# A change to a kernel

A Trainium2 kernel in raw Bass. Each change is traced through the code before it is run; then its result is given, and at the end why.

## The inputs

The reference program's inputs, by name, type and shape:

~~~text
x: float32 [50000, 256]
src: int32 [12500]
dst: int32 [12500]
L0_gnn_W: float32 [256, 64]
L0_gnn_Wl: float32 [4, 64]
L0_gnn_Wr: float32 [4, 64]
L0_gnn_b: float32 [64]
L0_mix_w_norm1: float32 [256]
L0_mix_w_qkv: float32 [256, 768]
L0_mix_w_out: float32 [256, 256]
L0_mix_b_out: float32 [256]
L0_mix_w_norm2: float32 [256]
L0_ffn_attention_mask: float32 [8, 1, 1, 64]
L0_ffn_wr: float32 [256, 1]
L0_ffn_br: float32 [1]
L0_ffn_w1: float32 [256, 1024]
L0_ffn_b1: float32 [1024]
L0_ffn_w2: float32 [1024, 256]
L0_ffn_b2: float32 [256]
~~~

## The kernel

This version passes the check below. Parts that the changes do not touch are left out, as marked.

~~~python
from contextlib import ExitStack, contextmanager
import concourse.bass as bass
from concourse import mybir
ALU = mybir.AluOpType
ACT = mybir.ActivationFunctionType
AX = mybir.AxisListType
F32 = mybir.dt.float32
F16 = mybir.dt.float16
F32R = mybir.dt.float32r
I32 = mybir.dt.int32
P = 128
LN_EPS = 1e-5
RMS_EPS = 1e-6
# ... lines 14 to 16 left out
class At:
    def __init__(self, n, buf, turn, mod=2):
        self.n, self.buf, self.turn, self.mod = n, buf, turn, mod
    def __add__(self, k):
        return At(self.n + k, (self.buf + k) % self.mod, self.turn + (self.buf + k) // self.mod, self.mod)
    def inside(self, lo, hi):
        return not isinstance(self.n, int) or lo <= self.n < hi
    @property
    def pair(self):
        return At(self.n, self.buf % 2, self.turn * (self.mod // 2) + self.buf // 2)
def at_step(n, mod=2):
    return At(n, n % mod, n // mod, mod)
def run_steps(eng, body, peeled, loop_end, end, mod=2):
    run_plan(eng, body, ((False, 0, peeled), (True, peeled, loop_end), (False, loop_end, end)), mod)
def run_plan(eng, body, plan, mod=2):
    for looped, lo, hi in plan:
        if looped:
            assert lo % mod == 0 and hi % mod == 0
            with eng.Fori(lo // mod, hi // mod) as i:
                for k in range(mod):
                    body(At(mod * i + k if k else mod * i, k, i, mod))
        else:
            for n in range(lo, hi):
                body(at_step(n, mod))
def gps_layer(nc, x, src, dst, gnn_W, gnn_Wl, gnn_Wr, gnn_b, w_norm1, w_qkv, w_out, b_out, w_norm2,
              wr, br, w1, b1, w2, b2, out):
    N, D = x.shape
    E = src.shape[0]
    OD = gnn_W.shape[1]
    GH = gnn_Wl.shape[0]
# ... lines 47 to 49 left out
    T = 4
    ROWS = T * P
    NG = -(-N // ROWS)
# ... lines 53 to 55 left out
    EP, EC = 125, 100
    assert EP * EC == E and SEEN_P * T == SEEN and NG % 2 == 0
    PADN = 400 * P
    MSG = GH * OD + GH
    TP, TC = 125, 400
# ... lines 61 to 70 left out
    acc_d = nc.dram_tensor("gnn_acc", (PADN, MSG), F32, kind="Internal").ap()
    gnn_d = nc.dram_tensor("gnn_rows", (PADN, D), F32, kind="Internal").ap()
    aux_d = nc.dram_tensor("aux_rows", (N, 4), F32, kind="Internal").ap()
    wt_d = nc.dram_tensor("router_rows", (N, 1), F32, kind="Internal").ap()
    with ExitStack() as whole:
# ... lines 76 to 78 left out
        def sem(name):
            held.append(nc.alloc_semaphore(name=name))
            return held[-1]
        def wait_apart(eng, signal, value):
            eng.wait_ge(signal, value)
            if not isinstance(value, int):
                eng.sem_inc(passed[0], 1)
# ... lines 86 to 96 left out
        before = keep("before", [P, P])
        after = keep("after", [P, P])
# ... lines 99 to 114 left out
        scale_a = keep("scale_a", [P, NG * T])
        back_a = keep("back_a", [P, NG * T])
        rw_a = keep("rw_a", [P, 4])
        wD = keep("wD", [P, KB, OD + GH])
        wS = keep("wS", [P, KB, GH])
        halfneg = keep("halfneg", [P, 8])
        early = whole.enter_context(ExitStack())
        zero = early.enter_context(nc.sbuf_tensor("zero", [P, 8 * MSG], F32))
        ebrow = early.enter_context(nc.sbuf_tensor("ebrow", [P, 8 * GH, OD], F32))
        with phase() as ph:
            def sb(name, shape, dt=F32):
                return ph.enter_context(nc.sbuf_tensor(name, shape, dt))
            gw = sb("gw", [P, KB, OD])
            wlr = sb("wlr", [2 * GH, OD])
            wlrT = sb("wlrT", [OD, 2 * GH])
# ... lines 130 to 152 left out
            with nc.Block() as block:
                @block.sync
                def _(sp):
                    loads = 0
                    with nc.allow_non_contiguous_dma(reason="a few small weight columns"):
                        for dst_ap, src_ap in (
                            (gw[:], gnn_W.rearrange("(k p) n -> p k n", p=P)),
                            (wlr[0:GH, :], gnn_Wl), (wlr[GH:2 * GH, :], gnn_Wr),
# ... lines 161 to 189 left out
                def _(dve):
# ... lines 191 to 195 left out
                    dve.memset(halfneg[:], -0.5)
# ... lines 197 to 217 left out
                    dve.tensor_copy(ebrow[:], eb[:].unsqueeze(1).to_broadcast([P, 8 * GH, OD])).then_inc(eb_rows, 1)
                    dve.wait_ge(fold_t, 1)
                    dve.tensor_copy(gwT[:], pT[0:OD, 0:KB * P].rearrange("p (k n) -> p k n", k=KB)).then_inc(fold_c, 1)
                    dve.tensor_copy(wlrT[:], pT[0:OD, KB * P:KB * P + 2 * GH]).then_inc(fold_c, 1)
                    dve.tensor_copy(wD[:, :, 0:OD], gw[:]).then_inc(fold_d, 1)
                    dve.wait_ge(fold_m, 1)
                    pv = pW[:, 0:KB * 2 * GH].rearrange("p (k n) -> p k n", k=KB)
                    dve.tensor_copy(wS[:], pv[:, :, 0:GH]).then_inc(fold_d, 1)
                    dve.tensor_copy(wD[:, :, OD:OD + GH], pv[:, :, GH:2 * GH]).then_inc(fold_d, 1)
# ... lines 227 to 231 left out
                def _(pe):
# ... lines 233 to 236 left out
                    pe.transpose(pT[0:OD, KB * P:KB * P + 2 * GH], wlr[:], ident[0:2 * GH, 0:2 * GH]).then_inc(fold_t, 1)
                    pe.wait_ge(fold_c, 2)
                    for k in range(KB):
                        last = pe.matmul(pW[:, 2 * GH * k:2 * GH * (k + 1)], gwT[:, k, :], wlrT[:], start=True, stop=True)
                    last.then_inc(fold_m, 1)
        A_STEPS, B_STEPS = (24, 74), (76, 96)
        A_PER, B_PER = 2, 5
        assert (A_STEPS[1] - A_STEPS[0]) * A_PER == EC and (B_STEPS[1] - B_STEPS[0]) * B_PER == EC
        PLAN = ((False, 0, 2), (True, 2, 24), (False, 24, 26), (True, 26, 72), (False, 72, 78), (True, 78, 94),
                (False, 94, NG + 1))
        with phase() as ph:
            def sb(name, shape, dt=F32):
                return ph.enter_context(nc.sbuf_tensor(name, shape, dt))
            def two(name, shape, dt=F32):
# ... lines 251 to 257 stand in the diff
            norm, normT = two("norm", [P, 2, D]), two("normT", [P, 2 * KB, P])
# ... lines 259 to 268 stand in the diff
            pK = ph.enter_context(nc.psum_tensor("p1K", [P, T, D], F32))
            pGm = [ph.enter_context(nc.psum_tensor(f"p1G{m}", [P, 512], F32)) for m in range(KB)]
            pE = ph.enter_context(nc.psum_tensor("pE", [P, 2 * KB * P], F32))
            pF = ph.enter_context(nc.psum_tensor("pF", [P, 512], F32))
            pX = pF[:, 0:OD + GH]
            pS = pF[:, OD + GH:OD + GH + P]
            pM = pF[:, OD + GH + P:OD + GH + P + MSG]
            idx_init, idx_load, idx_float = sem("index_blank"), sem("index_loaded"), sem("index_float")
            ix_goal = sem("target_columns_ready")
            ix_col, ix_col2, ix_col3 = sem("edge_columns_ready"), sem("sum_columns_ready"), sem("goal_columns_ready")
            got = [sem(f"ends_gathered{u}") for u in range(2)]
            e_stat, e_aggr, e_veps, e_rstd = sem("ends_stats"), sem("ends_aggregated"), sem("ends_var_eps"), sem("ends_rstd")
            normed, e_turned, e_copied = sem("ends_normed"), sem("ends_turned"), sem("ends_copied")
            filled, spread, eq = sem("shared_bank_filled"), sem("own_spread"), sem("same_ready")
            counted, clipped, gap = sem("earlier_counted"), sem("earlier_clipped"), sem("dump_gap")
            target, target_i = sem("target_float"), sem("target_ready")
# ... lines 285 to 296 stand in the diff
            k_rdy, k_exp, k_min, k_elu, k_mask = sem("k_ready"), sem("k_exp_ready"), sem("k_min_ready"), sem("k_elu_ready"), sem("k_seen_rows_cleared")
            gram, g_copy, g_turn, gT_rdy = sem("gram_added"), sem("gram_copied"), sem("gram_turned"), sem("gramT_copied")
            kv_rdy, kv_m, m_rdy, m_copy = sem("kvT_ready"), sem("kvT_masked"), sem("mix_ready"), sem("mix_copied")
# ... lines 300 to 318 stand in the diff
            with nc.Block() as block:
                @block.sync
                def _(sp):
                    wait_apart(sp, idx_init, 3)
                    for t, a in ((i_dst, dst), (i_src, src), (i_own, src)):
                        sp.dma_start(t[0:EP, :], a.rearrange("(p c) -> p c", c=EC)).then_inc(idx_load, 16)
                    za = acc_d.rearrange("r c -> (r c)").rearrange("(g p c) -> g p c", p=P, c=8 * MSG)
                    ga = gnn_d.rearrange("(g p j) d -> g p (j d)", p=P, j=8)
                    def step(g, part):
                        if g.inside(0, NG):
                            if not first(g, 2):
                                wait_apart(sp, scaled_x, T * (g.n - 1))
                            sp.dma_start(xin[g.buf][:].rearrange("p j d -> p (j d)"), group_rows(x, g, D))\
                              .then_inc(x_in[g.buf], 16)
                        if part == "Z" or (part is None and g.n < A_STEPS[0]):
# ... lines 334 to 339 left out
                        elif part == "A" or (part is None and g.n < A_STEPS[1]):
                            sp.dma_start(ga[g.n - A_STEPS[0]], ebrow[:].rearrange("p a b -> p (a b)")).then_inc(prefilled, 16)
                    go(sp, step)
                @block.gpsimd
                def _(pool):
                    pool.iota(i_own[:], pattern=[[0, EC]], base=N, channel_multiplier=1).then_inc(idx_init, 1)
                    pool.iota(i_dst[:], pattern=[[0, EC]], base=0, channel_multiplier=0).then_inc(idx_init, 1)
                    pool.iota(i_src[:], pattern=[[0, EC]], base=0, channel_multiplier=0).then_inc(idx_init, 1)
                    pool.iota(i_dump[:], pattern=[[0, 1]], base=N, channel_multiplier=1).then_inc(idx_init, 1)
                    pool.wait_ge(idx_load, 48)
                    def scales(g):
                        u = g.buf
# ... lines 352 to 373 stand in the diff
                        if not first(c, 2):
                            wait_apart(pool, normed, 2 * (c.n - 1))
                        for side, idx in enumerate((i_dst, i_src)):
                            pool.tensor_copy(pair[c.buf][:, side:side + 1], idx[:, bass.ds(c.n, 1)]).then_inc(ix_col, 1)
                        wait_apart(pool, ix_col, 2 * (c.n + 1))
                        for side in range(2):
                            pool.indirect_dma_start(
                                out=ends[c.buf][:, side, :], out_offset=None, in_=x,
                                in_offset=bass.IndirectOffsetOnAxis(ap=pair[c.buf][:, side:side + 1], axis=0)
                            ).then_inc(got[c.buf], 16)
                    def end_scale(c):
                        wait_apart(pool, e_aggr, 2 * (c.n + 1))
                        if not first(c, 2):
                            wait_apart(pool, normed, 2 * (c.n - 1))
                        pool.tensor_scalar(ers[c.buf][:], emv[c.buf][:, :, 1], LN_EPS, 1.0, ALU.add, ALU.mult)\
                            .then_inc(e_veps, 1)
                        pool.wait_ge(e_veps, c.n + 1)
                        pool.tensor_tensor(ers[c.buf][:], ers[c.buf][:], halfneg[:, 0:2], ALU.pow).then_inc(e_rstd, 1)
                    def add_sums(c):
                        wait_apart(pool, target_i, c.n + 1)
                        if not first(c, 2):
                            wait_apart(pool, added, 16 * (c.n - 1))
                        pool.tensor_copy(goal[c.buf][:], i_acc[:, bass.ds(c.n, 1)]).then_inc(ix_goal, 1)
                        wait_apart(pool, ix_goal, c.n + 1)
                        if first(c):
                            pool.wait_ge(cleared, 16 * (PADN // (8 * P)))
                        else:
                            wait_apart(pool, added, 16 * c.n)
                        wait_apart(pool, tot_ready, c.n + 1)
                        pool.indirect_dma_start(
# ... lines 404 to 435 stand in the diff
                    scales(At(1, 1, 0))
                    def step(g, part):
                        slots_b = b_slots(g, part)
                        for c in a_slots(g, part):
                            if first(c) and c.n == 0:
                                gather(At(0, 0, 0))
                                gather(At(1, 1, 0))
                                end_scale(At(0, 0, 0))
                            if (c + 2).inside(0, EC):
                                gather(c + 2)
                            if (c + 1).inside(0, EC):
                                end_scale(c + 1)
                            if (c + -2).inside(0, EC):
# ... lines 449 to 456 left out
                    pool.wait_ge(placed, 16 * EC)
                @block.vector
                def _(dve):
# ... lines 460 to 466 left out
                    def stats(g):
                        u = g.buf
                        dve.wait_ge(x_in[u], 16 * (g.turn + 1))
                        if not first(g, 2):
                            dve.wait_ge(mm_s, g.n - 1)
                            dve.wait_ge(vs, g.n - 1)
                            dve.wait_ge(v_e, g.n - 1)
                        for j in range(T):
                            dve.bn_stats(st[u][:, j, :], xin[u][:, j, :]).then_inc(stat, 1)
                        for j in range(T):
                            wait_apart(dve, stat, T * g.n + j + 1)
                            dve.bn_aggr(mv[u][:, j, :], st[u][:, j, :]).then_inc(aggr, 1)
                    def elu_k(g):
                        u = g.buf
                        if not first(g, 2):
# ... lines 482 to 492 left out
                    def end_stats(c):
                        u = c.buf
                        dve.wait_ge(got[u], 32 * (c.turn + 1))
                        if not first(c, 2):
# ... lines 497 to 499 left out
                        if not first(c, 2):
# ... lines 501 to 503 left out
                        dve.tensor_copy(ownb[u][:], own[:, bass.ds(c.n, 1)].to_broadcast([P, P])).then_inc(spread, 1)
# ... lines 505 to 507 left out
                    def end_norm(c):
                        u = c.buf
                        dve.wait_ge(e_rstd, c.n + 1)
                        if not first(c, 2):
# ... lines 512 to 515 left out
                    def scores(c):
                        u = c.buf
                        dve.wait_ge(filled, c.n + 2)
                        dve.tensor_copy(ev[u][:, 0:GH], pX[:, OD:OD + GH]).then_inc(sc_copy, 1)
                        dve.wait_ge(sc_copy, c.n + 1)
                        if not first(c, 2):
                            dve.wait_ge(sc_exp, c.n - 1)
                        dve.scalar_tensor_tensor(out=ev[u][:, GH:2 * GH], in0=pX[:, OD:OD + GH], scalar=0.2,
                                                 in1=ev[u][:, 0:GH], op0=ALU.mult, op1=ALU.max).then_inc(sc_lrelu, 1)
                    def messages(c):
                        u = c.buf
                        dve.wait_ge(sc_exp, c.n + 1)
                        dve.tensor_tensor(msg[u][:, 0:GH * OD].rearrange("p (h d) -> p h d", h=GH),
                                          pX[:, 0:OD].unsqueeze(1).to_broadcast([P, GH, OD]),
                                          msg[u][:, GH * OD:MSG].unsqueeze(2).to_broadcast([P, GH, OD]), ALU.mult)\
                           .then_inc(msgs, 1)
                    def shared_sources(c):
# ... lines 533 to 545 left out
                                                 in1=ownb[u][:, 0:1], op0=ALU.mult, op1=ALU.add).then_inc(target, 1)
                        dve.wait_ge(target, c.n + 1)
                        dve.tensor_copy(i_acc[:, bass.ds(c.n, 1)], cnt[u][:, 3:4]).then_inc(target_i, 1)
                    def copy_sums(c):
                        u = c.buf
                        dve.wait_ge(filled, c.n + 3)
                        if not first(c, 2):
                            dve.wait_ge(added, 16 * (c.n - 1))
                        dve.tensor_copy(tot[u][:], pM).then_inc(tot_ready, 1)
                    def mean_rows(c):
                        u = c.buf
                        dve.wait_ge(fetched[u], 16 * (c.turn + 1))
                        dve.tensor_scalar(rr[u][:, 0:GH], ag[u][:, GH * OD:MSG], GNN_EPS, None, ALU.max).then_inc(guard, 1)
# ... lines 559 to 566 stand in the diff
                           .then_inc(mean_r, 1)
                        dve.wait_ge(mean_r, c.n + 1)
                        dve.tensor_tensor(v3, v3, gb_b[:].unsqueeze(1).to_broadcast([P, GH, OD]), ALU.add)\
                           .then_inc(biased, 1)
                    def elu_rows(c):
                        u = c.buf
                        dve.wait_ge(expd, c.n + 1)
                        dve.tensor_scalar(ge[u][:], ge[u][:], 1.0, -1.0, ALU.min, ALU.add).then_inc(mined, 1)
                        dve.wait_ge(mined, c.n + 1)
                        dve.tensor_tensor(gv[u][:], gv[u][:], ge[u][:], ALU.max).then_inc(elud, 1)
                    stats(At(0, 0, 0))
                    stats(At(1, 1, 0))
                    def edge_tile(c):
                        if first(c) and c.n == 0:
                            end_stats(At(0, 0, 0))
                        if c.inside(0, EC):
                            end_norm(c)
                        if (c + -1).inside(0, EC):
                            scores(c + -1)
                        if (c + 1).inside(0, EC):
                            end_stats(c + 1)
                        if (c + -2).inside(0, EC):
                            copy_sums(c + -2)
                        if (c + -1).inside(0, EC):
                            messages(c + -1)
                        if c.inside(0, EC):
                            shared_sources(c)
                    def node_tile(c):
                        if c.inside(0, EC):
                            mean_rows(c)
                        if (c + -1).inside(0, EC):
# ... lines 598 to 622 left out
                    dve.wait_ge(g_copy, KB)
                    for m in range(KB):
                        dve.tensor_scalar(ks8[:, m, :], mask8[:, m, :], gsb[:, m, D:D + 1], None, ALU.mult)
                    dve.wait_ge(m_rdy, 1)
                    dve.tensor_copy(mix[:], pT[:, :, 0:D]).then_inc(m_copy, 1)
                @block.scalar
                def _(act):
                    def scale_x(g):
                        u = g.buf
                        act.wait_ge(x_in[u], 16 * (g.turn + 1))
                        act.wait_ge(s_rdy, g.n + 1)
                        act.wait_ge(sh_s, g.n + 1)
                        if not first(g, 2):
# ... lines 636 to 642 stand in the diff
                            act.wait_ge(k_rdy, 2 * (g.n - 1))
                        act.activation(xT[g.buf][:], pT[:], ACT.Copy).then_inc(copied, 1)
                    def exp_k(g):
                        u = g.buf
                        if not first(g, 2):
                            act.wait_ge(k_elu, 2 * (g.n - 1))
                        for h in range(2):
                            part = slice(HALF * h, HALF * h + HALF)
                            act.wait_ge(k_rdy, 2 * g.n + h + 1)
                            act.activation(ke[u][:, part, :], pK[:, part, :], ACT.Exp).then_inc(k_exp, 1)
                    def copy_ends(c):
                        u = c.buf
                        act.wait_ge(e_turned, c.n + 1)
                        if not first(c, 2):
                            act.wait_ge(filled, c.n)
                        act.activation(normT[u][:].rearrange("p a b -> p (a b)"), pE[:], ACT.Copy).then_inc(e_copied, 1)
                    def exp_scores(c):
                        u = c.buf
                        act.wait_ge(sc_lrelu, c.n + 1)
                        if not first(c, 2):
                            act.wait_ge(filled, c.n + 1)
# ... lines 664 to 671 stand in the diff
                    def edge_tile(c):
                        if c.inside(0, EC):
                            copy_ends(c)
                        if (c + -1).inside(0, EC):
                            exp_scores(c + -1)
                    def step(g, part):
                        slots_a, slots_b = a_slots(g, part), b_slots(g, part)
                        for c in slots_a[0:1]:
                            edge_tile(c)
                        if (g + 1).inside(0, NG):
                            scale_x(g + 1)
                        for c in slots_b[0:2]:
                            if c.inside(0, EC):
# ... lines 685 to 691 left out
                        for c in slots_b[2:]:
                            if c.inside(0, EC):
# ... lines 694 to 696 left out
                def _(pe):
                    def turn(g):
                        pe.wait_ge(scaled_x, T * (g.n + 1))
                        if not first(g):
# ... lines 701 to 705 left out
                    def project(g, h):
                        pe.wait_ge(copied, g.n + 1)
                        if not first(g):
# ... lines 709 to 714 left out
                    def add_gram(g, h):
# ... lines 716 to 719 left out
                        for j in range(HALF * h, HALF * h + HALF):
                            for m in range(KB):
                                last = pe.matmul(pGm[m][:, 0:D + 1], kk[g.buf][:, j, m * P:(m + 1) * P], xs[g.buf][:, j, :],
                                                 start=(first(g) and j == 0), stop=(final and j == T - 1),
# ... lines 724 to 726 left out
                    def turn_ends(c):
                        u = c.buf
                        pe.wait_ge(normed, 2 * (c.n + 1))
                        if not first(c):
# ... lines 731 to 738 left out
                    def fill_shared(c):
                        if not first(c):
                            pe.wait_ge(msgs, c.n)
                        if c.inside(0, EC):
                            pe.wait_ge(eq, c.n + 1)
                        if not first(c, 2):
                            pe.wait_ge(tot_ready, c.n - 1)
                        if not first(c):
                            v = (c + 1).buf
                            last = pe.matmul(pM, same[v][:], msg[v][:], start=True, stop=True, skip_group_check=True)
                        if c.inside(0, EC):
# ... lines 750 to 754 left out
                            for k in range(KB):
                                last = pe.matmul(pX[:, OD:OD + GH], normT[u][:, KB + k, :], wS[:, k, :], start=False,
                                                 stop=(k == KB - 1), skip_group_check=True)
                        if (c + 1).inside(0, EC):
# ... lines 759 to 762 left out
                    turn(At(0, 0, 0))
                    def step(g, part):
# ... lines 765 to 769 left out
                        for k in range(2):
                            c = slots_a[k] if slots_a else None
                            halves[2 * k]()
                            if c is not None and c.inside(0, EC):
                                turn_ends(c)
                            halves[2 * k + 1]()
                            if c is not None and c.inside(0, EC + 1):
                                if first(c):
# ... lines 778 to 780 left out
                        if (g + 1).inside(0, NG):
                            turn(g + 1)
# ... lines 783 to 799 left out
        with phase() as ph:
            def sb(name, shape, dt=F32):
                return ph.enter_context(nc.sbuf_tensor(name, shape, dt))
            def two(name, shape, dt=F32):
                return [sb(f"{name}{u}", shape, dt) for u in range(2)]
            RING = 4
            xin, gin, xg = ([sb(f"{name}{u}", [P, T, D]) for u in range(RING)] for name in ("x2in", "g2in", "xg"))
            xs, xb = two("xs2", [P, T, D]), [sb(f"xb{u}", [P, T, D]) for u in range(RING)]
            xT = two("xT2", [P, KB, ROWS])
            qn, qe = sb("qn", [P, KB, ROWS]), sb("qe", [P, KB, ROWS])
            qq, qz = two("qq", [P, KB, ROWS]), two("qz", [P, KB, ROWS])
            den, z = sb("den", [P, T * ATTN_HEADS]), two("z", [P, T * ATTN_HEADS])
            zT = sb("zT", [ATTN_HEADS, ROWS])
            hh = two("hh", [P, T, D])
            junk, junk2 = sb("junk2", [P, T, D]), sb("junk3", [P, T, D])
            ssq, r1, r2 = two("ssq", [P, T]), two("r1", [P, T]), two("r2", [P, T])
            t1, x2, base = sb("t1", [P, T, D]), two("x2_", [P, T, D]), two("base", [P, T, D])
            st, mv = sb("st2", [P, T, 6]), two("mv2", [P, T, 2])
            dots = two("dots", [P, T])
            a1, nb = two("a1", [P, T]), two("nb", [P, T])
            fa = two("fa", [P, T])
            aux = two("aux", [P, T, 4])
            wv = two("wv", [P, T])
# ... lines 823 to 845 left out
            def run(eng, step, end):
                run_steps(eng, step, RING, NG - 2 - (NG - 2) % RING - RING, end, mod=RING)
            with nc.Block() as block:
                @block.sync
                def _(sp):
# ... lines 851 to 856 left out
                    def store(g):
                        u = g.pair.buf
# ... lines 859 to 867 left out
                    load(at_step(0, RING))
                    load(at_step(1, RING))
# ... lines 870 to 879 left out
                def _(pool):
# ... lines 881 to 883 left out
                    def add_gnn(g):
                        pool.wait_ge(x_in[g.buf], 16 * (g.turn + 1))
                        wait_apart(pool, g_in[g.buf], 16 * (g.turn + 1))
# ... lines 887 to 889 left out
                    def add_h(g):
                        wait_apart(pool, xg_s, g.n + 1)
                        pool.wait_ge(h_s, g.n + 1)
                        pool.tensor_tensor(xg[g.buf][:], xg[g.buf][:], hh[g.pair.buf][:], ALU.add).then_inc(xh_s, 1)
                    def rms(g):
                        u = g.pair.buf
# ... lines 896 to 898 left out
                        pool.tensor_scalar(r1[u][:], ssq[u][:], 1.0 / D, RMS_EPS, ALU.mult, ALU.add).then_inc(ms_s, 1)
                        wait_apart(pool, ms_s, g.n + 1)
                        pool.tensor_tensor(r1[u][:], r1[u][:], halfneg[:, 0:T], ALU.pow).then_inc(r_s, 1)
                    def second_norm(g):
                        u = g.pair.buf
                        wait_apart(pool, ag_s, T * (g.n + 1))
                        if not fresh(g):
                            pool.wait_ge(base_s, T * (g.n - 1))
                            pool.wait_ge(f_s, g.n - 1)
                            wait_apart(pool, a_out[u], 32 * g.pair.turn)
                        pool.tensor_scalar(r2[u][:], mv[u][:, :, 1], LN_EPS, 1.0, ALU.add, ALU.mult).then_inc(ve_s, 1)
                        wait_apart(pool, ve_s, g.n + 1)
                        pool.tensor_tensor(r2[u][:], r2[u][:], halfneg[:, 0:T], ALU.pow).then_inc(rr_s, 1)
                        wait_apart(pool, rr_s, g.n + 1)
                        pool.tensor_scalar(a1[u][:], r2[u][:], 1.0, 1.0, ALU.add, ALU.mult).then_inc(a1_s, 1)
                        pool.tensor_tensor(nb[u][:], mv[u][:, :, 0], r2[u][:], ALU.mult).then_inc(nb_s, 1)
# ... lines 915 to 930 left out
                def _(dve):
                    def elu_q(g):
# ... lines 933 to 935 left out
                        dve.scalar_tensor_tensor(out=qq[g.pair.buf][:], in0=pQ[:], scalar=0.0, in1=qe[:],
                                                 op0=ALU.max, op1=ALU.add).then_inc(q_elu, 1)
                    def norm_q(g):
                        u = g.pair.buf
# ... lines 940 to 943 left out
                    def bias_x(g):
                        u = g.pair.buf
# ... lines 946 to 948 left out
                        for j in range(T):
                            dve.scalar_tensor_tensor(out=xb[g.buf][:, j, :], in0=xs[u][:, j, :],
                                                     scalar=back_a[:, bass.ds(T * g.n + j, 1)], in1=bout_b[:],
                                                     op0=ALU.mult, op1=ALU.add).then_inc(xb_s, 1)
                    def residual(g):
                        u = g.pair.buf
# ... lines 955 to 959 left out
                    def recip_den(g):
# ... lines 961 to 965 left out
                        dve.reciprocal(z[g.pair.buf][:], den[:]).then_inc(z_rdy, 1)
                    def finish_x2(g):
                        u = g.pair.buf
# ... lines 969 to 983 left out
                        for j in range(T):
                            wait_apart(dve, st_s, T * g.n + j + 1)
                            dve.bn_aggr(mv[u][:, j, :], st[:, j, :]).then_inc(ag_s, 1)
# ... lines 987 to 993 left out
                    def make_aux(g):
                        u = g.pair.buf
# ... lines 996 to 999 left out
                        if not fresh(g):
                            dve.wait_ge(a_out[u], 32 * g.pair.turn)
                        dve.tensor_copy(aux[u][:, :, 0], mv[u][:, :, 0])
# ... lines 1003 to 1021 left out
                def _(act):
                    def scale_x(g):
                        u = g.pair.buf
                        act.wait_ge(x_in[g.buf], 16 * (g.turn + 1))
# ... lines 1026 to 1028 left out
                        for j in range(T):
                            act.activation(xs[u][:, j, :], xin[g.buf][:, j, :], ACT.Identity,
                                           bias=shift_a[:, bass.ds(T * g.n + j, 1)],
                                           scale=scale_a[:, bass.ds(T * g.n + j, 1)]).then_inc(xs_s, 1)
                    def exp_q(g):
# ... lines 1034 to 1036 left out
                        act.activation(qn[:], pQ[:], ACT.Relu, scale=-1.0).then_inc(q_neg, 1)
# ... lines 1038 to 1040 left out
                        act.activation(qe[:], qn[:], ACT.Exp, scale=-1.0).then_inc(q_exp, 1)
# ... lines 1042 to 1046 left out
                    def make_base(g):
                        u = g.pair.buf
# ... lines 1049 to 1051 left out
                        if not fresh(g):
                            act.wait_ge(o_out[u], 16 * g.pair.turn)
                        for j in range(T):
                            act.activation(base[u][:, j, :], x2[u][:, j, :], ACT.Identity, bias=nb[u][:, j:j + 1],
                                           scale=a1[u][:, j:j + 1]).then_inc(base_s, 1)
                    def copy_x(g):
# ... lines 1058 to 1060 left out
                        act.activation(xT[g.pair.buf][:], pT[:], ACT.Copy).then_inc(copied, 1)
                    def squares(g):
                        u = g.pair.buf
# ... lines 1064 to 1071 left out
                    scale_x(at_step(0, RING))
                    copy_x(at_step(0, RING))
# ... lines 1074 to 1088 left out
                def _(pe):
                    def turn(g):
# ... lines 1091 to 1093 left out
                        for j in range(T):
                            for k in range(KB):
                                last = pe.transpose(pT[:, k, j * P:(j + 1) * P], xs[g.pair.buf][:, j, k * P:(k + 1) * P],
                                                    ident[:])
                        last.then_inc(turned, 1)
                    def project(g):
# ... lines 1100 to 1102 left out
                        for m in range(KB):
                            for k in range(KB):
                                last = pe.matmul(pQ[:, m, :], wqkv[:, k, m * P:(m + 1) * P], xT[g.pair.buf][:, k, :],
                                                 start=(k == 0), stop=(k == KB - 1))
                        last.then_inc(q_rdy, 1)
                    def turn_z(g):
# ... lines 1109 to 1111 left out
                        for j in range(T):
                            last = pe.transpose(pZ[0:ATTN_HEADS, 0, j * P:(j + 1) * P],
                                                z[g.pair.buf][:, ATTN_HEADS * j:ATTN_HEADS * (j + 1)], ident[:])
# ... lines 1115 to 1120 left out
                    def attend(g):
# ... lines 1122 to 1124 left out
                        for j in range(T):
                            for k in range(KB):
                                last = pe.matmul(pA[:, j, :], qz[g.pair.buf][:, k, j * P:(j + 1) * P], mix[:, k, :],
                                                 start=(k == 0), stop=(k == KB - 1))
                        last.then_inc(at_rdy, 1)
                    def denominators(g):
# ... lines 1131 to 1133 left out
                        for j in range(T):
                            for k in range(KB):
                                last = pe.matmul(pZ[:, 1, ATTN_HEADS * j:ATTN_HEADS * (j + 1)],
                                                 qq[g.pair.buf][:, k, j * P:(j + 1) * P], ks8[:, k, :],
                                                 start=(k == 0), stop=(k == KB - 1))
                        last.then_inc(den_rdy, 1)
                    turn(at_step(0, RING))
                    def step(g):
# ... lines 1142 to 1149 left out
                        if (g + 1).inside(0, NG):
                            turn(g + 1)
# ... lines 1152 to 1158 left out
        with phase() as ph:
            def sb(name, shape, dt=F32):
                return ph.enter_context(nc.sbuf_tensor(name, shape, dt))
            w1s, w2s = sb("w1s", [P, KB, H]), sb("w2s", [P, FB, D])
            w = sb("w", [TP, TC])
            sgn = sb("sgn", [TP, TC], I32)
            key = sb("key", [TP, TC], I32)
            half_i = sb("half_i", [TP, 2, TC], I32)
            hi = sb("hi", [TP, TC])
            lo = sb("lo", [TP, TC])
# ... lines 1169 to 1174 left out
            bit = sb("bit", [TP, 2])
# ... lines 1176 to 1180 left out
            offi = sb("offi", [TP, 3], I32)
# ... lines 1182 to 1188 left out
            with nc.Block() as block:
# ... lines 1190 to 1217 left out
                def _(dve):
# ... lines 1219 to 1227 left out
                    wi = w[:].bitcast(I32)
# ... lines 1229 to 1233 left out
                    link(dve.tensor_copy(hi[:], half_i[:, 0, :]))
                    link(dve.tensor_copy(lo[:], half_i[:, 1, :]))
                    def search(vals, col, base_n):
                        per = 5
                        c0 = done[0]
                        with dve.Fori(0, 16) as i:
                            dve.tensor_tensor(cand[:], thr[:, col:col + 1], bit[:, col:col + 1], ALU.add).then_inc(c_, 1)
                            dve.wait_ge(c_, c0 + per * i + 1)
# ... lines 1242 to 1245 left out
                            dve.wait_ge(c_, c0 + per * i + 2)
                            dve.tensor_tensor(hit[:], hit[:], bit[:, col:col + 1], ALU.mult).then_inc(c_, 1)
                            dve.wait_ge(c_, c0 + per * i + 3)
                            dve.tensor_tensor(thr[:, col:col + 1], thr[:, col:col + 1], hit[:], ALU.add).then_inc(c_, 1)
                            dve.tensor_scalar(bit[:, col:col + 1], bit[:, col:col + 1], 0.5, None, ALU.mult).then_inc(c_, 1)
                            dve.wait_ge(c_, c0 + per * i + 5)
                        done[0] += per * 16
                    search(hi, 0, 0)
                    link(dve.tensor_scalar(m1[:], hi[:], thr[:, 0:1], 70000.0, ALU.is_gt, ALU.mult))
                    link(dve.tensor_scalar(m2[:], hi[:], thr[:, 0:1], None, ALU.is_equal))
                    link(dve.scalar_tensor_tensor(out=m2[:], in0=lo[:], scalar=1.0, in1=m2[:], op0=ALU.add, op1=ALU.mult))
                    link(dve.scalar_tensor_tensor(out=lo[:], in0=m2[:], scalar=-1.0, in1=m1[:], op0=ALU.add, op1=ALU.add))
                    search(lo, 1, 16)
                    dve.tensor_scalar(m1[:], lo[:], thr[:, 1:2], None, ALU.is_gt, ALU.add, accum_out=cnt[:]).then_inc(cnts, 1)
                    link(dve.tensor_scalar(m2[:], lo[:], thr[:, 1:2], None, ALU.is_equal))
# ... lines 1261 to 1281 left out
        with phase() as ph:
            def sb(name, shape, dt=F32):
                return ph.enter_context(nc.sbuf_tensor(name, shape, dt))
            def two(name, shape, dt=F32):
                return [sb(f"{name}{u}", shape, dt) for u in range(2)]
# ... lines 1287 to 1290 left out
            rank0i = sb("rank0i", [TP, ROWS], I32)
            slot_i = sb("slot_i", [P, T], I32)
# ... lines 1293 to 1299 left out
            tok = some(RING, "tok", [P, T], I32)
# ... lines 1301 to 1323 left out
            def run(eng, step, end):
                run_steps(eng, step, 4, NF - 1 - (NF - 1) % 4 - 4, end, mod=RING)
            with nc.Block() as block:
                @block.gpsimd
                def _(pool):
# ... lines 1329 to 1331 left out
                    def fetch_rows(g):
# ... lines 1333 to 1335 left out
                        for j in range(T):
                            for t, table in ((brow, out), (axr, aux_d)):
                                pool.indirect_dma_start(
                                    out=t[g.buf][:, j, :], out_offset=None, in_=table,
                                    in_offset=bass.IndirectOffsetOnAxis(ap=tok[g.buf][:, j:j + 1], axis=0),
                                    bounds_check=N - 1, oob_is_err=False).then_inc(fetch[g.buf], 16)
                    def put_rows(g):
                        for j in range(T):
                            wait_apart(pool, r_s, T * g.n + j + 1)
                            pool.indirect_dma_start(
                                out=out, out_offset=bass.IndirectOffsetOnAxis(ap=tok[g.buf][:, j:j + 1], axis=0),
                                in_=res[g.buf % 2][:, j, :], in_offset=None,
                                bounds_check=N - 1, oob_is_err=False).then_inc(put[g.buf], 16)
                    fetch_rows(at_step(0, RING))
                    fetch_rows(at_step(1, RING))
# ... lines 1351 to 1359 left out
                def _(dve):
# ... lines 1361 to 1377 left out
                    def find_tokens(g):
# ... lines 1379 to 1400 left out
                        if not fresh(g, RING):
                            dve.wait_ge(put[g.buf], 16 * T * g.turn)
                        dve.tensor_tensor(tok[g.buf][:], cntj[:, 2 * T:3 * T], past[:], ALU.add).then_inc(tf_s, 1)
                        dve.tensor_scalar(slot[:], slot[:], float(ROWS), None, ALU.add).then_inc(sl_s, 1)
                    def norm_rows(g):
                        u = g.buf
                        dve.wait_ge(fetch[u], 32 * T * (g.turn + 1))
# ... lines 1408 to 1420 left out
                    def finish_rows(g):
# ... lines 1422 to 1428 left out
                        if not fresh(g, 2):
                            before_g = g + -2
                            dve.wait_ge(put[before_g.buf], 16 * T * (before_g.turn + 1))
# ... lines 1432 to 1435 left out
                    for n in range(3):
                        pick_ranks(at_step(n, RING))
                        find_tokens(at_step(n, RING))
                    norm_rows(at_step(0, RING))
                    low_y(at_step(0, RING))
# ... lines 1441 to 1455 left out
                def _(act):
# ... lines 1457 to 1468 left out
                    high_y(at_step(0, RING))
# ... lines 1470 to 1477 left out
                def _(pe):
# ... lines 1479 to 1485 left out
                    def turn(g):
# ... lines 1487 to 1515 left out
                    for n in range(3):
                        look_up(at_step(n, RING), range(T))
                    turn(at_step(0, RING))
                    def step(g):
                        up(g)
                        if (g + 1).inside(0, NF):
                            turn(g + 1)
# ... lines 1523 to 1546 left out
~~~

## The check

Each version is built for the chip and then run in the instruction-level simulator with its race detector on. The run must end, and the outputs must be finite and agree with the reference within bounds. A version can fail by a data race, a semaphore race, a deadlock, NaN or inf, wrong values, a read of memory that it has not written, or a refusal by the build. The simulator fills memory that was never written with NaN and refuses most reads of bytes that still belong to an earlier tile.

## Change 1, to the kernel above

~~~diff
--- before.py
+++ after.py
@@ -251,7 +251,8 @@
                 return [sb(f"{name}{u}", shape, dt) for u in range(2)]
             i_dst, i_src, i_own = sb("i_dst", [P, EC], I32), sb("i_src", [P, EC], I32), sb("i_own", [P, EC], I32)
             i_acc, i_dump = sb("i_acc", [P, EC], I32), sb("i_dump", [P, 1], I32)
-            pair, goal, put_ix = two("pair", [P, 2], I32), two("goal", [P, 1], I32), two("put_ix", [P, 1], I32)
+            pair, goal = two("pair", [P, 2], I32), two("goal", [P, 1], I32)
+            get_ix, put_ix = ([sb(f"{name}{u}", [P, 1], I32) for u in range(5)] for name in ("get_ix", "put_ix"))
             dump, own = sb("dump", [P, 1]), sb("own", [P, EC])
             ends = two("ends", [P, 2, D])
             est, emv, ers = two("est", [P, 2, 6]), two("emv", [P, 2, 2]), two("ers", [P, 2])
@@ -259,10 +260,12 @@
             ownb, same, junk = two("ownb", [P, P]), two("same", [P, P]), two("junk", [P, P])
             cnt, ev = two("cnt", [P, 4]), two("ev", [P, 2 * GH])
             msg, tot = two("msg", [P, MSG]), two("tot", [P, MSG])
-            ag, rr, gv, ge = two("ag", [P, MSG]), two("rr", [P, 2 * GH]), two("gv", [P, D]), two("ge", [P, D])
+            BRING = 5
+            ag, rr, gv, ge = ([sb(f"{name}{u}", [P, n]) for u in range(BRING)]
+                              for name, n in (("ag", MSG), ("rr", 2 * GH), ("gv", D), ("ge", D)))
             xin, xs, xT = two("xin", [P, T, D]), two("xs", [P, T, D + 1]), two("xT", [P, KB, ROWS])
             st, mv = two("pst", [P, T, 6]), two("pmv", [P, T, 2])
-            sc, sv, rq, sh = two("psc", [P, T]), two("psv", [P, T]), two("prq", [P, T]), two("psh", [P, T])
+            sv, sr, sh = two("psv", [P, 2 * T]), two("psr", [P, 2 * T]), two("psh", [P, T])
             ke, kk = two("ke", [P, T, D]), two("kk", [P, T, D])
             gsb, gT, kvT = sb("gsb", [P, KB, D + 1]), sb("gT", [P, KB, D]), sb("kvT", [P, KB, P])
             pT = ph.enter_context(nc.psum_tensor("p1T", [P, KB, ROWS], F32))
@@ -285,12 +288,12 @@
             sc_copy, sc_lrelu, sc_exp = sem("score_copied"), sem("score_lrelu"), sem("score_exp")
             msgs, tot_ready, added = sem("messages_ready"), sem("sums_copied"), sem("sums_added")
             cleared, prefilled = sem("accumulators_zero"), sem("default_rows_written")
-            fetched = [sem(f"sums_fetched{u}") for u in range(2)]
+            fetched = [sem(f"sums_fetched{u}") for u in range(BRING)]
             guard, recip, mean_r, biased = sem("rowsum_guarded"), sem("rowsum_reciprocal"), sem("rows_normalised"), sem("rows_biased")
             expd, mined, elud, placed = sem("rows_exp"), sem("rows_min"), sem("rows_elu"), sem("rows_placed")
             x_in = [sem(f"x_loaded{u}") for u in range(2)]
             stat, aggr, vs, s_rdy = sem("x_stats"), sem("x_aggregated"), sem("x_scale_var"), sem("x_scale_ready")
-            v_e, r_rdy, iv, bk = sem("x_var_eps"), sem("x_rstd_ready"), sem("x_root_ready"), sem("x_back_ready")
+            v_e, iv, bk = sem("x_var_eps"), sem("x_root_ready"), sem("x_back_ready")
             mm_s, sh_s, kept = sem("x_mean_scaled"), sem("x_shift_ready"), sem("x_stats_kept")
             one_col, scaled_x = sem("one_column_ready"), sem("xs_ready")
             turned, copied = sem("xs_turned"), sem("xT_copied")
@@ -300,19 +303,19 @@
             HALF = T // 2
             def first(c, k=1):
                 return isinstance(c.n, int) and c.n < k
-            def slots(g, per, lo, hi):
+            def slots(g, per, lo, hi, mod):
                 if isinstance(g.n, int):
-                    return [At(c, c % 2, c // 2) for c in range((g.n - lo) * per, (g.n - lo + 1) * per)]
-                return [At((g.n - lo) * per + k, (g.buf * per + k) % 2, (g.turn - lo // 2) * per + (g.buf * per + k) // 2)
-                        for k in range(per)]
+                    return [at_step(c, mod) for c in range((g.n - lo) * per, (g.n - lo + 1) * per)]
+                return [At((g.n - lo) * per + k, (g.buf * per + k) % mod,
+                           (g.turn - lo // 2) * (2 * per // mod) + (g.buf * per + k) // mod, mod) for k in range(per)]
             def a_slots(g, looped):
                 if looped not in (None, "A") or (looped is None and not A_STEPS[0] <= g.n <= A_STEPS[1]):
                     return []
-                return slots(g, A_PER, *A_STEPS)
+                return slots(g, A_PER, *A_STEPS, 2)
             def b_slots(g, looped):
                 if looped not in (None, "B") or (looped is None and not B_STEPS[0] <= g.n <= B_STEPS[1]):
                     return []
-                return slots(g, B_PER, *B_STEPS)
+                return slots(g, B_PER, *B_STEPS, BRING)
             def go(eng, body):
                 for part, entry in zip((None, "Z", None, "A", None, "B", None), PLAN):
                     run_plan(eng, lambda g: body(g, part), (entry,))
@@ -352,22 +355,21 @@
                         if not first(g, 2):
                             wait_apart(pool, scaled_x, T * (g.n - 1))
                         wait_apart(pool, aggr, T * (g.n + 1))
-                        pool.tensor_scalar(sv[u][:], mv[u][:, :, 1], 1.0 + RMS_EPS, LN_EPS * RMS_EPS, ALU.mult, ALU.add)\
+                        pool.tensor_scalar(sv[u][:, 0:T], mv[u][:, :, 1], 1.0 + RMS_EPS, LN_EPS * RMS_EPS, ALU.mult, ALU.add)\
                             .then_inc(vs, 1)
-                        pool.tensor_scalar(rq[u][:], mv[u][:, :, 1], LN_EPS, 1.0, ALU.add, ALU.mult).then_inc(v_e, 1)
+                        pool.tensor_scalar(sv[u][:, T:2 * T], mv[u][:, :, 1], LN_EPS, 1.0, ALU.add, ALU.mult).then_inc(v_e, 1)
                         pool.tensor_scalar(sh[u][:], mv[u][:, :, 0], -1.0, 1.0, ALU.mult, ALU.mult).then_inc(mm_s, 1)
                         pool.wait_ge(vs, g.n + 1)
-                        pool.tensor_tensor(sc[u][:], sv[u][:], halfneg[:, 0:T], ALU.pow).then_inc(s_rdy, 1)
-                        pool.wait_ge(v_e, g.n + 1)
-                        pool.tensor_tensor(rq[u][:], rq[u][:], halfneg[:, 0:T], ALU.pow).then_inc(r_rdy, 1)
-                        pool.wait_ge(s_rdy, g.n + 1)
+                        wait_apart(pool, v_e, g.n + 1)
+                        pool.tensor_tensor(sr[u][:], sv[u][:], halfneg[:, 0:2 * T], ALU.pow).then_inc(s_rdy, 1)
+                        wait_apart(pool, s_rdy, g.n + 1)
                         pool.wait_ge(mm_s, g.n + 1)
-                        pool.tensor_tensor(sh[u][:], sh[u][:], sc[u][:], ALU.mult).then_inc(sh_s, 1)
-                        pool.tensor_tensor(sv[u][:], sv[u][:], sc[u][:], ALU.mult).then_inc(iv, 1)
+                        pool.tensor_tensor(sh[u][:], sh[u][:], sr[u][:, 0:T], ALU.mult).then_inc(sh_s, 1)
+                        pool.tensor_tensor(sv[u][:, 0:T], sv[u][:, 0:T], sr[u][:, 0:T], ALU.mult).then_inc(iv, 1)
+                        pool.tensor_copy(scale_a[:, bass.ds(g.n * T, T)], sr[u][:, 0:T]).then_inc(kept, 1)
                         pool.wait_ge(iv, g.n + 1)
-                        pool.wait_ge(r_rdy, g.n + 1)
-                        pool.tensor_tensor(back_a[:, bass.ds(g.n * T, T)], rq[u][:], sv[u][:], ALU.mult).then_inc(bk, 1)
-                        pool.tensor_copy(scale_a[:, bass.ds(g.n * T, T)], sc[u][:]).then_inc(kept, 1)
+                        pool.tensor_tensor(back_a[:, bass.ds(g.n * T, T)], sr[u][:, T:2 * T], sv[u][:, 0:T], ALU.mult)\
+                            .then_inc(bk, 1)
                         wait_apart(pool, sh_s, g.n + 1)
                         pool.tensor_copy(shift_a[:, bass.ds(g.n * T, T)], sh[u][:]).then_inc(kept, 1)
                     def gather(c):
@@ -404,32 +406,32 @@
                             out=acc_d, out_offset=bass.IndirectOffsetOnAxis(ap=goal[c.buf][:], axis=0),
                             in_=tot[c.buf][:], in_offset=None, compute_op=ALU.add).then_inc(added, 16)
                     def fetch_sums(c):
-                        if not first(c, 2):
-                            wait_apart(pool, mean_r, c.n - 1)
+                        if not first(c, BRING):
+                            wait_apart(pool, mean_r, c.n + 1 - BRING)
                         if first(c):
                             pool.wait_ge(added, 16 * EC)
-                        pool.tensor_copy(goal[c.buf][:], i_acc[:, bass.ds(c.n, 1)]).then_inc(ix_col2, 1)
+                        pool.tensor_copy(get_ix[c.buf][:], i_acc[:, bass.ds(c.n, 1)]).then_inc(ix_col2, 1)
                         wait_apart(pool, ix_col2, c.n + 1)
                         pool.indirect_dma_start(
                             out=ag[c.buf][:], out_offset=None, in_=acc_d,
-                            in_offset=bass.IndirectOffsetOnAxis(ap=goal[c.buf][:], axis=0)).then_inc(fetched[c.buf], 16)
+                            in_offset=bass.IndirectOffsetOnAxis(ap=get_ix[c.buf][:], axis=0)).then_inc(fetched[c.buf], 16)
                     def place(c):
-                        wait_apart(pool, elud, c.n + 1)
                         if first(c):
                             pool.wait_ge(prefilled, 16 * (PADN // (8 * P)))
-                        else:
-                            wait_apart(pool, placed, 16 * c.n)
+                        elif not first(c, BRING):
+                            wait_apart(pool, placed, 16 * (c.n + 1 - BRING))
                         pool.tensor_copy(put_ix[c.buf][:], i_acc[:, bass.ds(c.n, 1)]).then_inc(ix_col3, 1)
+                        wait_apart(pool, elud, c.n + 1)
                         wait_apart(pool, ix_col3, c.n + 1)
                         pool.indirect_dma_start(
                             out=gnn_d, out_offset=bass.IndirectOffsetOnAxis(ap=put_ix[c.buf][:], axis=0),
                             in_=gv[c.buf][:], in_offset=None).then_inc(placed, 16)
                     def node_tile(c):
                         if first(c) and c.n == 0:
-                            fetch_sums(At(0, 0, 0))
-                            fetch_sums(At(1, 1, 0))
-                        if (c + 2).inside(0, EC):
-                            fetch_sums(c + 2)
+                            for n in range(BRING - 1):
+                                fetch_sums(at_step(n, BRING))
+                        if (c + (BRING - 1)).inside(0, EC):
+                            fetch_sums(c + (BRING - 1))
                         if (c + -1).inside(0, EC):
                             place(c + -1)
                     scales(At(0, 0, 0))
@@ -559,8 +561,8 @@
                         dve.wait_ge(guard, c.n + 1)
                         dve.reciprocal(rr[u][:, GH:2 * GH], rr[u][:, 0:GH]).then_inc(recip, 1)
                         dve.wait_ge(recip, c.n + 1)
-                        if not first(c, 2):
-                            dve.wait_ge(placed, 16 * (c.n - 1))
+                        if not first(c, BRING):
+                            dve.wait_ge(placed, 16 * (c.n + 1 - BRING))
                         v3 = gv[u][:].rearrange("p (h d) -> p h d", h=GH)
                         dve.tensor_tensor(v3, ag[u][:, 0:GH * OD].rearrange("p (h d) -> p h d", h=GH),
                                           rr[u][:, GH:2 * GH].unsqueeze(2).to_broadcast([P, GH, OD]), ALU.mult)\
@@ -636,7 +638,7 @@
                             act.wait_ge(gram, g.n - 1)
                         for j in range(T):
                             act.activation(xs[u][:, j, 0:D], xin[u][:, j, :], ACT.Identity, bias=sh[u][:, j:j + 1],
-                                           scale=sc[u][:, j:j + 1]).then_inc(scaled_x, 1)
+                                           scale=sr[u][:, j:j + 1]).then_inc(scaled_x, 1)
                     def copy_x(g):
                         act.wait_ge(turned, g.n + 1)
                         if not first(g, 2):
@@ -664,8 +666,8 @@
                         act.activation(msg[u][:, GH * OD:MSG], ev[u][:, GH:2 * GH], ACT.Exp).then_inc(sc_exp, 1)
                     def exp_rows(c):
                         act.wait_ge(biased, c.n + 1)
-                        if not first(c, 2):
-                            act.wait_ge(elud, c.n - 1)
+                        if not first(c, BRING):
+                            act.wait_ge(elud, c.n + 1 - BRING)
                         act.activation(ge[c.buf][:], gv[c.buf][:], ACT.Exp).then_inc(expd, 1)
                     scale_x(At(0, 0, 0))
                     copy_x(At(0, 0, 0))
~~~

### Trace

1. The hunks in order.
- `goal` stays double. `get_ix` and `put_ix` become rings of five [P,1] int32.
- `ag`, `rr`, `gv`, `ge` become rings of five. `sc`, `rq` go; `sv`, `sr` are [P, 2T].
- `fetched` becomes five semaphores; `r_rdy` goes. `placed` stays one semaphore.
- `slots` takes a modulus: 2 for the A part, 5 for the B part.
- `scales` does one pow over 2T columns.
- `fetch_sums`, `place`, `node_tile`, `mean_rows`, `exp_rows` change their distances from 2 to BRING.
- `scale_x` reads `sr` instead of `sc`.

2. Does the slot arithmetic hold in the loops? For B, `lo` = 76 and `per` = mod = 5. At i = 39 and buf 0, g.n = 78 and the first c is 10. The buffer is 0 and the turn is (39-38)*2+0 = 2, and 10 = 5*2+0. At buf 1, k = 3, c is 18, the buffer is 8 % 5 = 3, the turn is 2+1 = 3, and 5*3+3 = 18. For A, `2 * per // mod` is 2, so at i = 13, buf 1, k = 1, c is 7, the buffer 1, the turn 2+1 = 3. `c + -1` at buffer 0 gives buffer 4, turn minus one. The indices are right.

3. Does `first(c, BRING)` miss any early c inside a loop? The looped B part starts at g = 78, c = 10. Steps 76 and 77 are peeled and cover c = 0 to 9, so integers serve every early case. The offset `c + 4` starts at 14 there, above 5.

4. `scales`: who writes `sr` before it is read? `tensor_tensor(sr[u][:], sv[u][:], halfneg[:, 0:2 * T], ALU.pow)` writes all eight columns. `halfneg` is [P, 8] and `memset(halfneg[:], -0.5)` fills it, with 2T = 8. Both halves of `sv` are awaited by `vs` and `v_e`. `wait_apart(pool, s_rdy, g.n + 1)` stands before every read of `sr`.

5. Does the in-place `sv[:, 0:T]` multiply disturb the pow? The pow has completed by the `s_rdy` wait. `back_a` reads `sv[:, 0:T]` after `iv`, and `sr[:, T:2T]` is the reciprocal root that `rq` used to hold. The values are unchanged. At g+2, `scaled_x` reaching T*(g+1) frees `sr` and `sh` from the scalar engine. Later Pool rewrites of `sv` or `sr`, at g+2, stand behind the waits of `scales` at g+1 on `vs` and `v_e`, which Pool instructions issued after those reads increment. The removed `r_rdy` had only its one printed wait, also removed. This hunk closes on the printed lines.

6. `fetch_sums` at c = 5 waits `mean_r` >= 1, and vector's mean_rows(0) follows `fetched[0]` >= 16. So the gather that used `get_ix[0]` and filled `ag[0]` is complete and `ag[0]` has been read. The prologue issues 0 to 3, then node_tile(0) issues 4. Five gathers use five semaphores, one in flight on each, and the vector wait `16 * (c.turn + 1)` names a full count.

7. Could these waits form a cycle? Pool's node_tile(c) asks `mean_r` >= c, meaning mean_rows(c-1), one tile back. It then places c-1 after elu_rows(c-1). mean_rows(c) asks for `placed` 16*(c-4), meaning places 0 to c-5, all issued by Pool's node_tile(c-4). Exp_rows(c) asks `elud` c-4. No wait points forward, so no deadlock appears, subject to the unprinted scalar lines.

8. `place`: how many scatters are in flight on `placed`? The old code held `wait_apart(placed, 16 * c.n)` for every c above 0, so there was one. Now c = 1 to 4 have no such wait, and c = 5 waits `placed` >= 16. Places 0, 1, 2, 3 and 4 may all be outstanding, gated only by `elud` and `ix_col3`.

9. Which increments can meet the wait at c = 5? Each scatter adds its 16 to the same `placed`. Under the Trainium skill's "DMA: Bandwidth & Descriptors", sixteen engines each post +1 independently, and two in-flight DMAs sharing a semaphore can fill each other's count. So `placed` >= 16 may be, for example, 12 from place 0 and 4 from place 1. The same holds for vector's `dve.wait_ge(placed, 16 * (c.n + 1 - BRING))` at c = 5, which then overwrites `gv[0]` while place 0 may still read it. Does `elud` order the scatters? It orders vector work before their issue, not the scatter just before. Does the shared Pool queue? That page states that two DMAs on one queue are not ordered in completion. Nothing closes it. A middle trip, c = 50, waits for 736 while places 46 to 49 may be outstanding, and has the same fault. The last wait, 16*EC, is a full total and is sound.

10. Do the scatters also overlap in DRAM? `i_own` is filled with N + p, and the load covers only `i_own` rows 0 to EP = 125. So partitions 125 to 127 keep N+125 to N+127 in every column. Unless the unprinted target lines change them, each place writes those same rows of `gnn_d`. Nodes repeated over nearby tiles do the same. Without the old wait, place(0) and place(1) are unordered writes to the same rows. The sums are final by then (`added` 16*EC), so repeated node rows carry equal values. This is a data race in principle, if the detector resolves the rows of indirect scatters. `put_rows` issues four scatters into `out` with no wait on `put` between them and passes, so whole-tensor tracking is not in use.

11. The `put_ix` ring rests on the same weak wait: `put_ix[0]` is rewritten at c = 5 after `placed` >= 16. Moving the copy before the `elud` wait is harmless, as `i_acc` has long been complete by then. The extra SBUF is three more copies of four small row tiles plus index columns. The total cannot be formed.

12. Weighing: the `scales` rewrite, slot arithmetic and gather ring hold. The fault is the single `placed` semaphore, now shared by several scatters in flight yet awaited at intermediate counts by Pool and vector. It is present from c = 5 on every schedule that lets scatters overlap. The overlapping `gnn_d` rows are a near rival and come earlier in time, but depend on how indirect rows are tracked. The forecast is a semaphore race on `placed`, with a data race second.

Verdict before the run: it fails with a semaphore race (chance of passing: 14 in 100).

### Result

The version failed with a data race.

~~~text
RaceCondition: Single-core race (core 0)
WRITE(gnn_rows) without proper synchronization with prior op WRITE(gnn_rows) that updates rows_placed to 16, but this WRITE only waited on rows_placed >= 0. Both are SDMA packets (numbered per (queue, engine) ring, over the whole run, in the order their producers registered them): prior is packet #306 on SWDGE queue 0 (qPoolDynamic) engine 15; current is packet #308 on SWDGE queue 0 (qPoolDynamic) engine 15: same ring (engine 15), but no packet from #306 up to (not including) #308 carries DMB or WB, and a bit on the later packet itself orders nothing before it. Remedy: DMB or WB on the earlier [cut]
Prior Instruction I-1154 :  PL DMACopy out=[dt.float32@gnn_rows_set:[[256, 51200], [1, 256]]] in=[dt.float32@gv0_set:[[256, 128], [1, 256]], dt.int32@put_ix0_set:[[1, 128], [1, 1]], R[Pool_last_index_1152]] queue=qPoolDynamic mode=Copy oob_is_err=True cce_op=AluOpType.bypass single_packet=False ant_dge_precooked=False  update:S[rows_placed]+=16
Current Instruction I-1183 :  PL DMACopy out=[dt.float32@gnn_rows_set:[[256, 51200], [1, 256]]] in=[dt.float32@gv1_set:[[256, 128], [1, 256]], dt.int32@put_ix1_set:[[1, 128], [1, 1]], R[Pool_last_index_1181]] queue=qPoolDynamic mode=Copy oob_is_err=True cce_op=AluOpType.bypass single_packet=False ant_dge_precooked=False  update:S[rows_placed]+=16
~~~

## Trying a fix

Steps 8 and 10 found it: I-1154 is `place(0)` reading `gv0`, bringing `rows_placed` to 16; I-1183 is `place(1)` reading `gv1`, having waited for 0 on `gnn_rows`. Every scatter needs `16 * c.n` before issue, which also cures step 9; the rings stay. The remedy text is cut.

~~~diff
--- before.py
+++ after.py
@@ -419,9 +419,9 @@
                         if first(c):
                             pool.wait_ge(prefilled, 16 * (PADN // (8 * P)))
-                        elif not first(c, BRING):
-                            wait_apart(pool, placed, 16 * (c.n + 1 - BRING))
                         pool.tensor_copy(put_ix[c.buf][:], i_acc[:, bass.ds(c.n, 1)]).then_inc(ix_col3, 1)
                         wait_apart(pool, elud, c.n + 1)
                         wait_apart(pool, ix_col3, c.n + 1)
+                        if not first(c):
+                            wait_apart(pool, placed, 16 * c.n)
                         pool.indirect_dma_start(
                             out=gnn_d, out_offset=bass.IndirectOffsetOnAxis(ap=put_ix[c.buf][:], axis=0),
~~~

One scatter is now in flight, so each increment of `placed` follows those that any wait counted, on Pool and vector alike. The index copy needs no wait of its own: `place(c-1)` waited for `16 * (c.n - 1)`, which covers `place(c-5)`. No wait points forward and no space is added. The remaining risk is a fault after the first scatters, in the looped tiles or a later phase; it looks small. Chance of passing: 88 in 100.

The patched version passed the check.

The check passed, so the reported pair is ordered. The wait of `16 * c.n` before every later scatter is a cure; by the code it also makes every intermediate count on `placed` a full one, though no run isolated that. The try's "waited for 0 on `gnn_rows`" is false: the message's 0 is a count on `rows_placed`. Overlap between scatters is given up; the rings stay. No other printed place needs mending. The patched version was not run on a chip.

## Why change 1 failed

The deciding rule is in the message and in the Trainium skill's page "DMA: Bandwidth & Descriptors": sharing a ring does not order two writes. A wait for the earlier scatter's full completion count would, and here it is missing; by the message, no packet between them carries a barrier bit either. Before the change, `wait_apart(pool, placed, 16 * c.n)` demanded that count ahead of every scatter after the first.

Harm on a chip from the reported pair is unclear. Repeated node rows would carry equal values, and use of the spare rows is not shown. Separately, by the same page, several scatters in flight make the intermediate counts unsafe, so `gv0` or `put_ix0` could be overwritten early (not run).

The trace in hindsight. Step 12 went wrong in its ranking. It put the semaphore race on `placed` first although that begins at c = 5. Step 10 had found the unordered writes of place(0) and place(1), and step 12 itself said that they "come earlier in time". It set them aside because they "depend on how indirect rows are tracked". Step 1 is also false where it says that `place` and `node_tile` change their distances from 2 to BRING: the old wait in `place` allowed one scatter in flight, as step 8 says, and the look-ahead in `node_tile` goes from 2 to `BRING - 1`, which is 4.

Step 10 had already supplied the answer. `pool.iota(i_own[:], ... base=N, channel_multiplier=1)` with a load of only `t[0:EP, :]` leaves the same three row numbers in every column, unless left-out lines alter what is made of them. A checker that resolves rows would therefore likely still find an overlap at c = 1, four tiles before the first weak wait.

The semaphore fault of steps 8 and 9 follows from the skill page but was not reached in the failing run. The patched version lacks it: each scatter after the first waits for `16 * c.n`, so the vector's counts of 16 at c = 5 and 736 at c = 50 can only mean completed scatters.

To carry over. When a change deepens a ring and relaxes a completion wait before an indirect DMA write, check the destination as well as the ring slots: if successive index columns name the same DRAM rows, the first such pair that no completion wait or explicit drain orders already races, ahead of any later shared-semaphore fault.
